# A change to a kernel

A Trainium2 kernel in Tile for eight cores. Each change is traced through the code before it is run; then its result is given, and at the end why.

## The inputs

From the reference program:

~~~python
kernel_name = 'mk_decoder_postln_d1_seqx_r8_10f5de'
~~~

The reference program's inputs, by name, type and shape, before any split over the cores:

~~~text
x: bfloat16 [16, 128, 128]
ctx_1024: bfloat16 [16, 77, 128]
L0_attn_W1: bfloat16 [128, 128]
L0_attn_W2: bfloat16 [128, 128]
L0_attn_W3: bfloat16 [128, 128]
L0_attn_Wo: bfloat16 [128, 128]
L0_xattn_Wq: bfloat16 [128, 128]
L0_ffn_gate_w: bfloat16 [128, 8]
L0_ffn_w1s: bfloat16 [8, 128, 512]
L0_ffn_w2s: bfloat16 [8, 512, 128]
L0_ffn_w3s: bfloat16 [8, 128, 512]
~~~

## The kernel

This version passes the check below. Lines that stand in the diff are not repeated here, as marked.

~~~python
import math
import numpy as np
import ml_dtypes
import concourse.bass as bass
import concourse.tile as tile
from concourse import mybir
from concourse.replica_groups import get_cc_xor_peer_info
BF = mybir.dt.bfloat16
F32 = mybir.dt.float32
HF = mybir.dt.float16
U32 = mybir.dt.uint32
ACTF = mybir.ActivationFunctionType
# ... lines 13 to 39 stand in the diff
    cos, sin = np.cos(fr), np.sin(fr)
    order = np.array([8 * r + c for c in range(8) for r in range(16)])
    cosT, sinT = cos[order].T, sin[order].T
# ... lines 43 to 357 stand in the diff
                k = (rank * ndma) % len(bits)
# ... lines 359 to 366 stand in the diff
~~~

## The check

Each version is built for the chip and then run in the instruction-level simulator with its race detector on. The run must end, and the outputs must be finite and agree with the reference within bounds. A version can fail by a data race, a semaphore race, a deadlock, NaN or inf, wrong values, a read of memory that it has not written, or a refusal by the build. The simulator fills memory that was never written with NaN and refuses most reads of bytes that still belong to an earlier tile. Tile gives a tile its slot at its first write; tiles of one tag take their slots in the order in which the code first writes them, while other ready work may be reordered; a deadlock over slots is found when the kernel is built.

## Change 1, to the kernel above

~~~diff
--- before.py
+++ after.py
@@ -13,27 +13,33 @@
 ALU = mybir.AluOpType
 AX = mybir.AxisListType
 POOL = mybir.EngineType.Pool
+PE = mybir.EngineType.PE
+ACT = mybir.EngineType.Activation
+DVE = mybir.EngineType.DVE
 NB = 2
 S = 128
 D = 128
 LK = 77
 NE = 8
 EPS = 1e-5
-C_ID, C_R, C_TQ, C_TK, C_MK = 0, 128, 384, 512, 640
-C_N = 640 + LK + 1
+C_PM, C_MK, C_BM, C_I16, C_IO = 0, 128, 206, 214, 230
+C_N = 238
 def input_shard_spec():
     cores = ("core_a", "core_b", "hbm")
     return {"x": (cores, None, None), "ctx_1024": (cores, None, None)}
 def _consts():
     t = np.zeros((128, C_N), np.float32)
-    t[:, C_ID:C_ID + 128] = np.eye(128)
     for c in range(8):
-        for d in range(16):
-            t[16 * c + d, C_R + 32 * c + d] = 1.0
-            if d % 2 == 0:
-                t[16 * c + d + 1, C_R + 32 * c + 16 + d] = -1.0
-            else:
-                t[16 * c + d - 1, C_R + 32 * c + 16 + d] = 1.0
+        for r in range(16):
+            t[8 * r + c, C_PM + 16 * c + r] = 1.0
+        t[16 * c:16 * c + 16, C_BM + c] = 1.0
+    for p in range(128):
+        t[p, C_I16 + p % 16] = 1.0
+    t[:, C_IO:C_IO + 8] = np.arange(8)
+    q = np.arange(128)[:, None]
+    k = np.arange(LK)[None, :]
+    t[:, C_MK:C_MK + LK] = np.where(k <= q, 0.0, -1e30)
+    rope = np.zeros((128, 256), np.float32)
     inv = 1.0 / 10000.0 ** (np.arange(0, 16, 2, dtype=np.float32) / 16)
     pos = np.arange(128, dtype=np.float32)
     fr = np.repeat(pos[:, None] * inv[None, :], 2, axis=-1)
@@ -43,315 +49,34 @@
     for g in range(2):
         for blk in range(4):
             rows = slice(64 * g + 16 * blk, 64 * g + 16 * blk + 16)
-            t[rows, C_TQ:C_TQ + 128] = cosT if blk < 2 else sinT
-            t[rows, C_TK:C_TK + 128] = cosT if blk % 2 == 0 else sinT
-    q = np.arange(128)[:, None]
-    k = np.arange(LK)[None, :]
-    t[:, C_MK:C_MK + LK] = np.where(k <= q, 0.0, -1e30)
-    return t
+            rope[rows, 0:128] = cosT if blk < 2 else sinT
+            rope[rows, 128:256] = cosT if blk % 2 == 0 else sinT
+    return t, rope
 def kernel(tc: tile.TileContext, ins: dict, outs: list) -> None:
     nc = tc.nc
     out = outs[0]
-    tab = _consts()
+    tab, rope = _consts()
     cdram = nc.inline_tensor(tab.astype(ml_dtypes.bfloat16), name="ktab")
-    rdram = nc.inline_tensor(tab[:, C_TQ:C_TQ + 256].astype(np.float16), name="krope")
-    bmask = np.zeros((128, 8), np.float32)
-    for c in range(8):
-        bmask[16 * c:16 * c + 16, c] = 1.0
-    i16 = np.zeros((128, 16), np.float32)
-    for p in range(128):
-        i16[p, p % 16] = 1.0
-    small = nc.inline_tensor(
-        np.concatenate([bmask, i16, np.tile(np.arange(8), (128, 1))], 1).astype(ml_dtypes.bfloat16), name="ksmall")
+    rdram = nc.inline_tensor(rope.astype(np.float16), name="krope")
+    recv = nc.dram_tensor("recv", [NB, 8, 128, D], BF)
     import contextlib
     with contextlib.ExitStack() as st:
         sb = st.enter_context(tc.sbuf_pool(name="sb", bufs=1))
         wk = st.enter_context(tc.sbuf_pool(name="wk", bufs=3))
         pp = st.enter_context(tc.tile_pool(name="ps", bufs=1, space=bass.MemoryType.PSUM))
-        def ps(name, shape, bank, dt=F32):
-            return pp.tile(shape, dt, name=name, offset=bank * 2048)
-        nc.scalar.preload_act_table_set("natural_log_exp_and_others")
-        xs = sb.tile([128, NB, D], BF, name="xs")
-        ct = sb.tile([128, C_N], BF, name="ct")
-        rt = sb.tile([128, 256], HF, name="rt")
-        sm = sb.tile([128, 32], BF, name="sm")
-        w1 = sb.tile([128, 128], BF, name="w1")
-        w2 = sb.tile([128, 128], BF, name="w2")
-        w3 = sb.tile([128, 128], BF, name="w3")
-        wo = sb.tile([128, 128], BF, name="wo")
-        wq = sb.tile([128, 128], BF, name="wq")
-        cx = sb.tile([LK, NB, D], BF, name="cx")
-        gw = sb.tile([128, NE], BF, name="gw")
-        fw1 = sb.tile([128, NE, 512], BF, name="fw1")
-        fw3 = sb.tile([128, NE, 512], BF, name="fw3")
-        fw2 = sb.tile([128, NE, 4, 128], BF, name="fw2")
-        nc.sync.dma_start(out=xs[:], in_=ins["x"].rearrange("b s e -> s b e"))
-        nc.scalar.dma_start(out=ct[:], in_=cdram[:])
-        nc.sync.dma_start(out=w1[:], in_=ins["L0_attn_W1"][:, :])
-        nc.gpsimd.dma_start(out=w2[:], in_=ins["L0_attn_W2"][:, :])
-        nc.scalar.dma_start(out=w3[:], in_=ins["L0_attn_W3"][:, :])
-        nc.scalar.dma_start(out=rt[:], in_=rdram[:])
-        nc.sync.dma_start(out=sm[:], in_=small[:])
-        nc.sync.dma_start(out=wo[:], in_=ins["L0_attn_Wo"][:, :])
-        nc.gpsimd.dma_start(out=wq[:], in_=ins["L0_xattn_Wq"][:, :])
-        nc.sync.dma_start(out=cx[:], in_=ins["ctx_1024"].rearrange("b s e -> s b e"))
-        nc.gpsimd.dma_start(out=gw[:], in_=ins["L0_ffn_gate_w"][:, :])
-        w1r = ins["L0_ffn_w1s"].rearrange("e h i -> h e i")
-        w3r = ins["L0_ffn_w3s"].rearrange("e h i -> h e i")
-        w2r = ins["L0_ffn_w2s"].rearrange("e (p j) h -> p e j h", j=4)
-        for lo in (0, 4):
-            nc.sync.dma_start(out=fw1[:, lo:lo + 4], in_=w1r[:, lo:lo + 4])
-            nc.sync.dma_start(out=fw3[:, lo:lo + 4], in_=w3r[:, lo:lo + 4])
-            nc.sync.dma_start(out=fw2[:, lo:lo + 4], in_=w2r[:, lo:lo + 4])
-        recv = sb.tile([128, 8, NB, D], BF, name="recv")
-        mine = sb.tile([128, NB, D], BF, name="mine")
-        nc.gpsimd.memset(recv[:], 0.0)
-        cc_cm = tc.collective(replica_groups=[list(range(8))], shared_outs=[recv[:]], sems=NB)
-        cc = st.enter_context(cc_cm)
-        ident = ct[:, C_ID:C_ID + 128]
-        nm = [sb.tile([128, 2, 64], BF, name=f"nm{b}") for b in range(NB)]
-        vaug = [sb.tile([128, 8, 32], HF, name=f"vaug{b}") for b in range(NB)]
-        vx = sb.tile([LK, NB, D], HF, name="vx")
+        tiles = _loads(tc, nc, ins, sb, cdram, rdram, recv)
+        cc = st.enter_context(tc.collective(replica_groups=[list(range(8))], shared_outs=[recv[:]], sems=NB))
+        with tc.manual_schedule(engines={PE, ACT, DVE, POOL}):
+            mine = _compute(tc, nc, ins, sb, wk, pp, tiles)
         for b in range(NB):
-            nc.gpsimd.memset(nm[b][:], 0.0)
-            nc.gpsimd.memset(vaug[b][:], 1.0)
-        idf = sb.tile([128, 128], F32, name="idf")
-        gwf = sb.tile([128, NE], F32, name="gwf")
-        io8 = sb.tile([128, NE], F32, name="io8")
-        mm = nc.tensor.matmul
-        xT_p = ps("xT_p", [128, NB, 128], 6)
-        for b in range(NB):
-            mm(xT_p[:, b], lhsT=xs[:, b], rhs=ident, start=True, stop=True)
-        xT = sb.tile([128, NB, 128], BF, name="xT")
-        nc.vector.tensor_copy(xT[:], xT_p[:])
-        wcq_p = ps("wcq_p", [128, 8, 2, 2, 16], 7)
-        wck_p = ps("wck_p", [128, 8, 2, 32], 0)
-        R = ct[:, C_R:C_R + 256].rearrange("p (c t d) -> p c t d", c=8, t=2)
-        for t in range(2):
-            mm(wcq_p[:, :, t], lhsT=w1[:], rhs=R[:, :, t].unsqueeze(2).to_broadcast([128, 8, 2, 16]),
-               start=True, stop=True)
-        mm(wck_p[:], lhsT=w2[:], rhs=R.rearrange("p c t d -> p c (t d)").unsqueeze(2).to_broadcast([128, 8, 2, 32]),
-           start=True, stop=True)
-        wc = sb.tile([128, 2, 8, 64], BF, name="wc")
-        nc.scalar.copy(wc[:, 0].rearrange("p c m -> p (c m)"), wcq_p[:].rearrange("p c t u d -> p (c t u d)"))
-        nc.vector.tensor_copy(wc[:, 1].rearrange("p c m -> p (c m)"), wck_p[:].rearrange("p c u m -> p (c u m)"))
-        qs, ks, ST = [], [], []
-        tq = rt[:, 0:128].unsqueeze(1).to_broadcast([128, 4, 128])
-        tk = rt[:, 128:256].unsqueeze(1).to_broadcast([128, 4, 128])
-        for b in range(NB):
-            qk = ps(f"qk{b}", [128, 2, 4, 8, 16], 2 + 2 * b)
-            for w in range(2):
-                for c in range(8):
-                    lt = wc[:, w, c]
-                    for g in range(2):
-                        mm(qk[64 * g:64 * g + 64, w, :, c, :], lhsT=lt, rhs=xT[:, b, 64 * g:64 * g + 64],
-                           start=(c == 0), stop=(c == 7), skip_group_check=True)
-            q = sb.tile([128, 4, 128], HF, name=f"q{b}")
-            k = sb.tile([128, 4, 128], HF, name=f"k{b}")
-            nc.vector.tensor_tensor(q[:].rearrange("p i (r c) -> p i c r", c=8), qk[:, 0],
-                                    tq.rearrange("p i (c r) -> p i c r", c=8), ALU.mult)
-            nc.vector.tensor_tensor(k[:], qk[:, 1].rearrange("p i c r -> p i (c r)"), tk, ALU.mult)
-            qs.append(q)
-            ks.append(k)
-        nmT, E = [], []
-        for b in range(NB):
-            s_p = ps(f"s{b}", [128, 2, 4, 128], 0 if b == 0 else 2)
-            for i in range(4):
-                for g in range(2):
-                    sl = slice(64 * g, 64 * g + 64)
-                    mm(s_p[:, g, i], lhsT=qs[b][sl, i], rhs=ks[b][sl, i], start=True, stop=True)
-            nc.vector.tensor_reduce(nm[b][:, :, 0:4], s_p[:], axis=AX.X, op=ALU.max, negate=True)
-        prep = ps("prep", [128, 4, 128], 6)
-        mm(prep[:, 0], lhsT=w3[:], rhs=ident, start=True, stop=True)
-        mm(prep[:, 1], lhsT=wo[:], rhs=ident, start=True, stop=True)
-        mm(prep[:, 2], lhsT=wq[:], rhs=ident, start=True, stop=True)
-        mm(prep[:, 3], lhsT=wq[:], rhs=wq[:], start=True, stop=True)
-        wT = sb.tile([128, 3, 128], BF, name="wT")
-        G = sb.tile([128, 128], HF, name="G")
-        nc.scalar.copy(wT[:], prep[:, 0:3])
-        nc.scalar.mul(G[:], prep[:, 3], 1.0 / math.sqrt(D))
-        vt_p = ps("vt_p", [128, 256], 7)
-        mm(vt_p[:], lhsT=wT[:, 0], rhs=xT[:].rearrange("p b s -> p (b s)"), start=True, stop=True)
-        vt = sb.tile([128, NB, 8, 16], HF, name="vt")
-        nc.scalar.copy(vt[:].rearrange("p b h r -> p (b h r)"), vt_p[:])
-        vexp = [sb.tile([128, 8, 8, 16], HF, name=f"vexp{b}") for b in range(NB)]
-        for b in range(NB):
-            nc.gpsimd.tensor_tensor(
-                vexp[b][:], vt[:, b].unsqueeze(2).to_broadcast([128, 8, 8, 16]),
-                sm[:, 0:8].unsqueeze(1).unsqueeze(3).to_broadcast([128, 8, 8, 16]), ALU.mult)
-        for b in range(NB):
-            v_p = ps(f"v_p{b}", [128, 8, 16], 7)
-            for h in range(8):
-                mm(v_p[:, h], lhsT=vexp[b][:, h].rearrange("p c r -> p (c r)"), rhs=sm[:, 8:24], start=True, stop=True)
-            nc.scalar.copy(vaug[b][:, :, 0:16], v_p[:])
-        ctx_p = ps("ctx_p", [128, NB, LK], 6)
-        for b in range(NB):
-            mm(ctx_p[:, b], lhsT=cx[:, b], rhs=ct[0:LK, C_ID:C_ID + LK], start=True, stop=True)
-        ctxT = sb.tile([128, NB, LK], BF, name="ctxT")
-        nc.scalar.copy(ctxT[:], ctx_p[:])
-        gc_p = ps("gc_p", [128, NB, LK], 6)
-        mm(gc_p[:], lhsT=G[:], rhs=ctxT[:], start=True, stop=True)
-        GC = sb.tile([128, NB, LK], HF, name="GC")
-        nc.scalar.copy(GC[:], gc_p[:])
-        vx_p = ps("vx_p", [LK, NB, D], 6)
-        for b in range(NB):
-            mm(vx_p[:, b], lhsT=ctxT[:, b], rhs=wT[:, 2], start=True, stop=True)
-        nc.scalar.copy(vx[:], vx_p[:])
-        nc.gpsimd.tensor_copy(idf[:], ident)
-        nc.gpsimd.tensor_copy(gwf[:], gw[:])
-        nc.gpsimd.tensor_copy(io8[:], sm[:, 24:32])
-        for b in range(NB):
-            t_p = ps(f"t{b}", [128, 2, 4, 128], 4 if b == 0 else 0)
-            for i in range(4):
-                for g in range(2):
-                    sl = slice(64 * g, 64 * g + 64)
-                    mm(t_p[:, g, i], lhsT=ks[b][sl, i], rhs=qs[b][sl, i], start=(i == 0), stop=False, skip_group_check=True)
-            nt_p = ps(f"nt_p{b}", [128, 128], 6 + b)
-            mm(nt_p[:], lhsT=nm[b][:].rearrange("p g i -> p (g i)"), rhs=ident, start=True, stop=True)
-            nt = sb.tile([128, 128], BF, name=f"nt{b}")
-            nc.scalar.copy(nt[:], nt_p[:])
-            for i in range(4):
-                for g in range(2):
-                    sl = slice(64 * g, 64 * g + 64)
-                    sel = ct[sl, C_ID + 64 * g + i:C_ID + 64 * g + i + 1].to_broadcast([64, 128])
-                    mm(t_p[:, g, i], lhsT=sel, rhs=nt[sl, :], start=False, stop=True, skip_group_check=True)
-            e = sb.tile([128, 2, 4, 128], HF, name=f"e{b}")
-            nc.scalar.activation(e[:], t_p[:], ACTF.Exp, scale=1.0 / math.sqrt(8.0))
-            E.append(e)
-        def ln_stats(b, src, nm_):
-            s6 = wk.tile([128, 6], F32, name=f"s6{nm_}{b}")
-            mv = wk.tile([128, 2], F32, name=f"mv{nm_}{b}")
-            lg = wk.tile([128, 1], F32, name=f"lg{nm_}{b}")
-            rs = wk.tile([128, 1], F32, name=f"rs{nm_}{b}")
-            nc.vector.bn_stats(s6[:], src)
-            nc.vector.bn_aggr(mv[:], s6[:])
-            nc.scalar.activation(lg[:], mv[:, 1:2], ACTF.Ln, bias=epst[:, 0:1])
-            nc.scalar.activation(rs[:], lg[:], ACTF.Exp, scale=-0.5)
-            return mv, rs
-        epst = sb.tile([128, 1], F32, name="epst")
-        nc.vector.memset(epst[:], EPS)
-        x1f, x1b = [], []
-        for b in range(NB):
-            o_p = ps(f"o_p{b}", [128, 8, 32], 6 + b)
-            for h in range(8):
-                mm(o_p[:, h, 0:17], lhsT=E[b][:, h // 4, h % 4], rhs=vaug[b][:, h, 0:17], start=True, stop=True)
-            ri = wk.tile([128, 8], F32, name=f"ri{b}")
-            nc.vector.reciprocal(ri[:], o_p[:, :, 16])
-            o2 = wk.tile([128, 8, 16], HF, name=f"o2{b}")
-            nc.vector.tensor_tensor(o2[:], o_p[:, :, 0:16], ri[:].unsqueeze(2).to_broadcast([128, 8, 16]), ALU.mult)
-            r_p = ps(f"r_p{b}", [128, 128], 6 + b)
-            mm(r_p[:], lhsT=ident, rhs=xs[:, b], start=True, stop=False)
-            mm(r_p[:], lhsT=wT[:, 1], rhs=o2[:].rearrange("p h d -> p (h d)"), start=False, stop=True)
-            mv, rs = ln_stats(b, r_p[:], "a")
-            xb_ = wk.tile([128, 128], HF, name=f"x1b{b}")
-            nc.vector.tensor_scalar(xb_[:], r_p[:], mv[:, 0:1], rs[:, 0:1], ALU.subtract, ALU.mult)
-            x1b.append(xb_)
-            x1f.append(xb_)
-        x2f = sb.tile([128, NB, D], F32, name="x2f")
-        x2T = sb.tile([128, NB, 128], HF, name="x2T")
-        x2Tf = sb.tile([128, NB, 128], F32, name="x2Tf")
-        for b in range(NB):
-            xt_p = ps(f"x1T_p{b}", [128, 128], 6 + b)
-            mm(xt_p[:], lhsT=x1b[b][:], rhs=ident, start=True, stop=True)
-            x1T = wk.tile([128, 128], HF, name=f"x1T{b}")
-            nc.scalar.copy(x1T[:], xt_p[:])
-            sc_p = ps(f"sc_p{b}", [128, LK], 6 + b)
-            mm(sc_p[:], lhsT=ident, rhs=ct[:, C_MK:C_MK + LK], start=True, stop=False)
-            mm(sc_p[:], lhsT=x1T[:], rhs=GC[:, b], start=False, stop=True)
-            nx = wk.tile([128, 1], F32, name=f"nx{b}")
-            nc.vector.tensor_reduce(nx[:], sc_p[:], axis=AX.X, op=ALU.max, negate=True)
-            pr = wk.tile([128, LK], HF, name=f"pr{b}")
-            sumx = wk.tile([128, 1], F32, name=f"sumx{b}")
-            nc.scalar.activation(pr[:], sc_p[:], ACTF.Exp, bias=nx[:, 0:1], accum_out=sumx[:, 0:1])
-            rx = wk.tile([128, 1], F32, name=f"rx{b}")
-            nc.vector.reciprocal(rx[:], sumx[:])
-            pt_p = ps(f"pt_p{b}", [LK, 128], 6 + b)
-            mm(pt_p[:], lhsT=pr[:], rhs=ident, start=True, stop=True)
-            pT = wk.tile([LK, 128], HF, name=f"pT{b}")
-            nc.scalar.copy(pT[:], pt_p[:])
-            pv_p = ps(f"pv_p{b}", [128, 128], 6 + b)
-            mm(pv_p[:], lhsT=pT[:], rhs=vx[:, b], start=True, stop=True)
-            t2 = wk.tile([128, 128], F32, name=f"t2{b}")
-            nc.vector.scalar_tensor_tensor(t2[:], pv_p[:], rx[:, 0:1], x1f[b][:], ALU.mult, ALU.add)
-            mv, rs = ln_stats(b, t2[:], "b")
-            nc.vector.tensor_scalar(x2f[:, b], t2[:], mv[:, 0:1], rs[:, 0:1], ALU.subtract, ALU.mult)
-            x2t_p = ps(f"x2t_p{b}", [128, 128], 6 + b)
-            nc.tensor.transpose(x2t_p[:], x2f[:, b], idf[:])
-            nc.vector.tensor_copy(x2T[:, b], x2t_p[:])
-            nc.scalar.copy(x2Tf[:, b], x2t_p[:])
-        nc.scalar.preload_act_table_set("silu_and_others")
-        comb = []
-        for b in range(NB):
-            lg_p = ps(f"lg_p{b}", [128, NE], 6 + b)
-            mm(lg_p[:], lhsT=x2Tf[:, b], rhs=gwf[:], start=True, stop=True)
-            lg = wk.tile([128, NE], F32, name=f"lgt{b}")
-            m8 = wk.tile([128, 8], F32, name=f"m8{b}")
-            i8 = wk.tile([128, 8], U32, name=f"i8{b}")
-            i8f = wk.tile([128, 8], F32, name=f"i8f{b}")
-            dd = wk.tile([128, 1], F32, name=f"dd{b}")
-            p1 = wk.tile([128, 2], F32, name=f"p1{b}")
-            ca = wk.tile([128, NE], F32, name=f"ca{b}")
-            cb = wk.tile([128, NE], F32, name=f"cb{b}")
-            cm = wk.tile([128, NE], F32, name=f"cm{b}")
-            nc.vector.tensor_copy(lg[:], lg_p[:])
-            nc.vector.max(m8[:], lg[:])
-            nc.vector.max_index(i8[:], m8[:], lg[:])
-            nc.vector.tensor_copy(i8f[:], i8[:])
-            nc.vector.tensor_tensor(dd[:], m8[:, 0:1], m8[:, 1:2], ALU.subtract)
-            th = wk.tile([128, 1], F32, name=f"th{b}")
-            nc.scalar.activation(th[:], dd[:], ACTF.Tanh, scale=0.5)
-            nc.vector.tensor_scalar(p1[:, 0:1], th[:], 0.5, 0.5, ALU.mult, ALU.add)
-            nc.vector.tensor_scalar(p1[:, 1:2], th[:], -0.5, 0.5, ALU.mult, ALU.add)
-            nc.vector.tensor_scalar(ca[:], io8[:], i8f[:, 0:1], p1[:, 0:1], ALU.is_equal, ALU.mult)
-            nc.vector.tensor_scalar(cb[:], io8[:], i8f[:, 1:2], p1[:, 1:2], ALU.is_equal, ALU.mult)
-            nc.vector.tensor_tensor(cm[:], ca[:], cb[:], ALU.add)
-            comb.append(cm)
-        acc = [x2f[:, b] for b in range(NB)]
-        x2Tm = x2T[:].rearrange("p b s -> p (b s)")
-        pend = []
-        def second(e, hf, it, y_p):
-            for b in range(NB):
-                for j in range(2):
-                    mm(y_p[:, b], lhsT=it[:, j, 128 * b:128 * b + 128], rhs=fw2[:, e, 2 * hf + j],
-                       start=(hf == 0 and b == 0 and j == 0), stop=(hf == 1 and j == 1), skip_group_check=True)
-            if hf == 1:
-                for b in range(NB):
-                    a = wk.tile([128, 128], F32, name=f"acc{b}")
-                    nc.vector.scalar_tensor_tensor(a[:], y_p[:, b], comb[b][:, e:e + 1], acc[b], ALU.mult, ALU.add)
-                    acc[b] = a[:]
-        n = 0
-        y_p = None
-        for e in range(NE):
-            y_p = ps(f"y{e}", [128, NB, 128], 4 + e % 2)
-            for hf in range(2):
-                h1 = ps(f"h1_{e}_{hf}", [128, 2, 256], n % 2)
-                h3 = ps(f"h3_{e}_{hf}", [128, 2, 256], 2 + n % 2)
-                n += 1
-                for j in range(2):
-                    mm(h1[:, j], lhsT=fw1[:, e, 2 * hf + j::4], rhs=x2Tm, start=True, stop=True)
-                for j in range(2):
-                    mm(h3[:, j], lhsT=fw3[:, e, 2 * hf + j::4], rhs=x2Tm, start=True, stop=True)
-                sl = wk.tile([128, 2, 256], BF, name="sl")
-                it = wk.tile([128, 2, 256], BF, name="it")
-                nc.scalar.activation(sl[:], h1[:], ACTF.Silu)
-                nc.vector.tensor_tensor(it[:], h3[:], sl[:], ALU.mult)
-                pend.append((e, hf, it, y_p))
-                if len(pend) > 1:
-                    second(*pend.pop(0))
-        while pend:
-            second(*pend.pop(0))
-        nc.scalar.preload_act_table_set("natural_log_exp_and_others")
-        for b in range(NB):
-            mv, rs = ln_stats(b, acc[b], "c")
-            nc.vector.tensor_scalar(mine[:, b], acc[b], mv[:, 0:1], rs[:, 0:1], ALU.subtract, ALU.mult)
-            nc.sync.dma_start(out=out[b], in_=mine[:, b])
+            nc.scalar.dma_start(out=out[b], in_=mine[:, b])
         ndma = 4
         for arm in tc.SwitchCoreId(engines=[POOL], n=128):
             rank = arm.logical % 8
             if rank == 0:
                 cc.wait_entry_barrier(synchronizes=[recv[:]])
                 for b in range(NB):
-                    cc.wait_inc(cc.sems[b], 7 * ndma, acquire=[recv[:, :, b]])
+                    cc.wait_inc(cc.sems[b], 7 * ndma, acquire=[recv[b]])
             else:
                 peer = get_cc_xor_peer_info(arm.logical, rank)
                 bits = [i for i in range(16) if peer.peer_dma_mask >> i & 1]
@@ -359,8 +84,393 @@
                 use = (bits + bits)[k:k + ndma]
                 mask = sum(1 << i for i in use)
                 for b in range(NB):
-                    cc.remote_dma(recv[:, rank, b], mine[:, b], remote_sem=cc.sems[b],
+                    cc.remote_dma(recv[b, rank], mine[:, b], remote_sem=cc.sems[b],
                                   pid=peer.peer_pid, routing_id=peer.peer_routing_id, dma_engine_mask=mask)
-        orr = out.rearrange("(r b) s h -> b s r h", b=NB)
+        orr = out.rearrange("(r b) (q s) h -> b r q (s h)", b=NB, q=16)
         for b in range(NB):
-            nc.sync.dma_start(out=orr[b][:, 1:8], in_=recv[:, 1:8, b])
+            nc.sync.dma_start(out=orr[b][1:8], in_=recv[b, 1:8].rearrange("r (q s) h -> r q (s h)", q=16))
+def _loads(tc, nc, ins, sb, cdram, rdram, recv):
+    def T(name, shape, dt):
+        return sb.tile(shape, dt, name=name)
+    xs = T("xs", [128, NB, D], BF)
+    ct = T("ct", [128, C_N], BF)
+    rt = T("rt", [128, 256], HF)
+    w1, w2, w3, wo, wq = (T(n, [128, 128], BF) for n in ("w1", "w2", "w3", "wo", "wq"))
+    cx = T("cx", [LK, NB, D], BF)
+    gw = T("gw", [128, NE], BF)
+    fw1 = T("fw1", [128, NE, 512], BF)
+    fw3 = T("fw3", [128, NE, 512], BF)
+    fw2 = T("fw2", [128, NE, 4, 128], BF)
+    ident = T("ident", [128, 128], BF)
+    R = T("R", [128, 8, 2, 16], BF)
+    nm = [T(f"nm{b}", [128, 2, 64], BF) for b in range(NB)]
+    vaug = [T(f"vaug{b}", [128, 8, 32], HF) for b in range(NB)]
+    epst = T("epst", [128, 1], F32)
+    half = T("half", [128, 1], F32)
+    nc.sync.dma_start(out=w1[:], in_=ins["L0_attn_W1"][:, :])
+    nc.scalar.dma_start(out=w2[:], in_=ins["L0_attn_W2"][:, :])
+    nc.sync.dma_start(out=xs[:], in_=ins["x"].rearrange("b s e -> s b e"))
+    nc.scalar.preload_act_table_set("natural_log_exp_and_others")
+    nc.scalar.dma_start(out=w3[:], in_=ins["L0_attn_W3"][:, :])
+    nc.sync.dma_start(out=rt[:], in_=rdram[:])
+    nc.scalar.dma_start(out=ct[:], in_=cdram[:])
+    nc.sync.dma_start(out=cx[:], in_=ins["ctx_1024"].rearrange("b s e -> s b e"))
+    zero = T("zero", [128, 256], BF)
+    nc.vector.memset(zero[:], 0.0)
+    for b in range(NB):
+        nc.sync.dma_start(out=recv[b, 1:8].rearrange("r (q s) h -> (r q) (s h)", q=64)[:, 0:256].rearrange("(j p) f -> p j f", p=64),
+                          in_=zero[0:64].unsqueeze(1).to_broadcast([64, 7, 256]))
+    return xs, ct, rt, w1, w2, w3, wo, wq, cx, gw, fw1, fw3, fw2, ident, R, nm, vaug, epst, half
+def _compute(tc, nc, ins, sb, wk, pp, tiles):
+    mm = nc.tensor.matmul
+    V, A, G_ = nc.vector, nc.scalar, nc.gpsimd
+    def ps(name, shape, bank, dt=F32):
+        return pp.tile(shape, dt, name=name, offset=bank * 2048)
+    def T(name, shape, dt):
+        return sb.tile(shape, dt, name=name)
+    (xs, ct, rt, w1, w2, w3, wo, wq, cx, gw, fw1, fw3, fw2, ident, R, nm, vaug, epst, half) = tiles
+    w1r = ins["L0_ffn_w1s"].rearrange("e h i -> h e i")
+    w3r = ins["L0_ffn_w3s"].rearrange("e h i -> h e i")
+    w2r = ins["L0_ffn_w2s"].rearrange("e (p j) h -> p e j h", j=4)
+    G_.memset(ident[:], 0.0)
+    G_.affine_select(out=ident[:], in_=ident[:], compare_op=ALU.not_equal, fill=1.0, base=0,
+                     pattern=[[-1, 128]], channel_multiplier=1)
+    G_.dma_start(out=wq[:], in_=ins["L0_xattn_Wq"][:, :])
+    G_.dma_start(out=wo[:], in_=ins["L0_attn_Wo"][:, :])
+    G_.dma_start(out=gw[:], in_=ins["L0_ffn_gate_w"][:, :])
+    for lo in (0, 4):
+        nc.sync.dma_start(out=fw1[:, lo:lo + 4], in_=w1r[:, lo:lo + 4])
+        nc.sync.dma_start(out=fw3[:, lo:lo + 4], in_=w3r[:, lo:lo + 4])
+        nc.sync.dma_start(out=fw2[:, lo:lo + 4], in_=w2r[:, lo:lo + 4])
+    V.memset(epst[:], EPS)
+    V.memset(half[:], -0.5)
+    for b in range(NB):
+        V.memset(nm[b][:], 0.0)
+        V.memset(vaug[b][:], 1.0)
+    idv = ident[:].rearrange("p (c d two) -> p c d two", c=8, two=2)
+    R1 = R[:, :, 1].rearrange("p c (d two) -> p c d two", two=2)
+    V.tensor_copy(R[:, :, 0], ident[:].rearrange("p (c d) -> p c d", c=8))
+    V.tensor_scalar(R1[:, :, :, 0], idv[:, :, :, 1], -1.0, None, ALU.mult)
+    V.tensor_copy(R1[:, :, :, 1], idv[:, :, :, 0])
+    wcq_p = ps("wcq_p", [128, 8, 2, 2, 16], 7)
+    wck_p = ps("wck_p", [128, 8, 2, 32], 0)
+    for t in range(2):
+        mm(wcq_p[:, :, t], lhsT=w1[:], rhs=R[:, :, t].unsqueeze(2).to_broadcast([128, 8, 2, 16]),
+           start=True, stop=True)
+    mm(wck_p[:], lhsT=w2[:], rhs=R[:].rearrange("p c t d -> p c (t d)").unsqueeze(2).to_broadcast([128, 8, 2, 32]),
+       start=True, stop=True)
+    xT_p = ps("xT_p", [128, 4, 128], 6)
+    for b in range(NB):
+        mm(xT_p[:, b], lhsT=xs[:, b], rhs=ident[:], start=True, stop=True)
+    mm(xT_p[:, 2], lhsT=w3[:], rhs=ident[:], start=True, stop=True)
+    wc = T("wc", [128, 2, 8, 64], BF)
+    xT = T("xT", [128, NB, 128], BF)
+    w3T = T("w3T", [128, 128], BF)
+    A.copy(wc[:, 0].rearrange("p c m -> p (c m)"), wcq_p[:].rearrange("p c t u d -> p (c t u d)"))
+    V.tensor_copy(wc[:, 1].rearrange("p c m -> p (c m)"), wck_p[:].rearrange("p c u m -> p (c u m)"))
+    A.copy(xT[:], xT_p[:, 0:2])
+    A.copy(w3T[:], xT_p[:, 2])
+    qk = [ps(f"qk{b}", [128, 2, 4, 8, 16], 2 + 2 * b) for b in range(NB)]
+    def proj(b, w):
+        for c in range(8):
+            for g in range(2):
+                mm(qk[b][64 * g:64 * g + 64, w, :, c, :], lhsT=wc[:, w, c], rhs=xT[:, b, 64 * g:64 * g + 64],
+                   start=(c == 0), stop=(c == 7), skip_group_check=True)
+    for w in range(2):
+        proj(0, w)
+    vt_p = ps("vt_p", [128, 512], 7)
+    mm(vt_p[:, 0:256], lhsT=w3T[:], rhs=xT[:].rearrange("p b s -> p (b s)"), start=True, stop=True)
+    for w in range(2):
+        proj(1, w)
+    wst = T("wst", [128, 6], F32)
+    wmv = T("wmv", [128, 2], F32)
+    wqc = T("wqc", [128, 128], HF)
+    V.bn_stats(wst[:], wq[:])
+    V.bn_aggr(wmv[:], wst[:])
+    V.tensor_scalar(wqc[:], wq[:], wmv[:, 0:1], None, ALU.subtract)
+    prep = ps("prep", [128, 3, 128], 6)
+    mm(prep[:, 0], lhsT=wo[:], rhs=ident[:], start=True, stop=True)
+    mm(prep[:, 1], lhsT=wq[:], rhs=ident[:], start=True, stop=True)
+    mm(prep[:, 2], lhsT=wq[:], rhs=wqc[:], start=True, stop=True)
+    ctx_p = vt_p[:, 256:256 + NB * LK].rearrange("p (b k) -> p b k", b=NB)
+    for b in range(NB):
+        mm(ctx_p[:, b], lhsT=cx[:, b], rhs=ident[0:LK, 0:LK], start=True, stop=True)
+    tq = rt[:, 0:128].unsqueeze(1).to_broadcast([128, 4, 128])
+    tk = rt[:, 128:256].unsqueeze(1).to_broadcast([128, 4, 128])
+    qs = [T(f"q{b}", [128, 4, 128], HF) for b in range(NB)]
+    ks = [T(f"k{b}", [128, 4, 128], HF) for b in range(NB)]
+    raw = [[T(f"raw{b}{w}", [128, 4, 128], HF) for w in range(2)] for b in range(NB)]
+    flat = lambda b, w: qk[b][:, w].rearrange("p i c r -> p i (c r)")
+    vt = T("vt", [128, NB, 8, 16], HF)
+    V.tensor_tensor(qs[0][:], flat(0, 0), tq, ALU.mult)
+    A.copy(raw[0][1][:], flat(0, 1))
+    V.tensor_tensor(ks[0][:], raw[0][1][:], tk, ALU.mult)
+    A.copy(vt[:].rearrange("p b h r -> p (b h r)"), vt_p[:, 0:256])
+    for w in range(2):
+        A.copy(raw[1][w][:], flat(1, w))
+    vexp = [T(f"vexp{b}", [128, 8, 8, 16], HF) for b in range(NB)]
+    for b in range(NB):
+        G_.tensor_tensor(
+            vexp[b][:], vt[:, b].unsqueeze(2).to_broadcast([128, 8, 8, 16]),
+            ct[:, C_BM:C_BM + 8].unsqueeze(1).unsqueeze(3).to_broadcast([128, 8, 8, 16]), ALU.mult)
+    s_p = [ps(f"s{b}", [128, 2, 4, 128], 2 * b) for b in range(NB)]
+    def scores(b):
+        for i in range(4):
+            for g in range(2):
+                sl = slice(64 * g, 64 * g + 64)
+                mm(s_p[b][:, g, i], lhsT=qs[b][sl, i], rhs=ks[b][sl, i], start=True, stop=True)
+    def rmax(b, g):
+        V.tensor_reduce(nm[b][:, g, 0:4], s_p[b][:, g], axis=AX.X, op=ALU.max, negate=True)
+    wT = T("wT", [128, 2, 128], BF)
+    Gs = T("Gs", [128, 128], HF)
+    ctxT = T("ctxT", [128, NB, LK], BF)
+    GC = T("GC", [128, NB, LK], HF)
+    vx = T("vx", [LK, NB, D], HF)
+    wop = T("wop", [128, 128], BF)
+    A.copy(ctxT[:], ctx_p)
+    A.copy(wT[:], prep[:, 0:2])
+    A.mul(Gs[:], prep[:, 2], 1.0 / math.sqrt(D))
+    scores(0)
+    V.tensor_tensor(qs[1][:], raw[1][0][:], tq, ALU.mult)
+    rmax(0, 0)
+    V.tensor_tensor(ks[1][:], raw[1][1][:], tk, ALU.mult)
+    rmax(0, 1)
+    t_p = [ps(f"t{b}", [128, 2, 4, 128], 4 if b == 0 else 0) for b in range(NB)]
+    pb = [None, None]
+    nt = [T(f"nt{b}", [128, 128], BF) for b in range(NB)]
+    E = [T(f"e{b}", [128, 2, 4, 128], HF) for b in range(NB)]
+    def scoresT(b):
+        for i in range(4):
+            for g in range(2):
+                sl = slice(64 * g, 64 * g + 64)
+                mm(t_p[b][:, g, i], lhsT=ks[b][sl, i], rhs=qs[b][sl, i], start=(i == 0), stop=False,
+                   skip_group_check=True)
+    def nmT(b, g):
+        sl = slice(64 * g, 64 * g + 64)
+        mm(pb[b][sl, 0:128], lhsT=nm[b][:, g], rhs=ident[:], start=True, stop=True)
+        A.copy(nt[b][sl], pb[b][sl, 0:128])
+    def addmax(b, g):
+        sl = slice(64 * g, 64 * g + 64)
+        for i in range(4):
+            sel = ident[sl, 64 * g + i:64 * g + i + 1].to_broadcast([64, 128])
+            mm(t_p[b][:, g, i], lhsT=sel, rhs=nt[b][sl, :], start=False, stop=True, skip_group_check=True)
+        A.activation(E[b][:, g], t_p[b][:, g], ACTF.Exp, scale=1.0 / math.sqrt(8.0))
+    def vmm(b):
+        for h in range(8):
+            mm(pb[b][:, 128 + 16 * h:144 + 16 * h], lhsT=vexp[b][:, h].rearrange("p c r -> p (c r)"),
+               rhs=ct[:, C_I16:C_I16 + 16], start=True, stop=True)
+        A.copy(vaug[b][:, :, 0:16], pb[b][:, 128:256].rearrange("p (h d) -> p h d", h=8))
+    pb[0] = ps("pb0", [128, 512], 6)
+    scores(1)
+    scoresT(0)
+    nmT(0, 0)
+    gc_p = vt_p[:, 0:NB * LK].rearrange("p (b k) -> p b k", b=NB)
+    mm(gc_p, lhsT=Gs[:], rhs=ctxT[:], start=True, stop=True)
+    mm(vt_p[:, 256:384], lhsT=ct[:, C_PM:C_PM + 128], rhs=wT[:, 0], start=True, stop=True)
+    addmax(0, 0)
+    A.copy(GC[:], gc_p)
+    A.copy(wop[:], vt_p[:, 256:384])
+    nmT(0, 1)
+    rmax(1, 0)
+    rmax(1, 1)
+    addmax(0, 1)
+    vmm(0)
+    for b in range(NB):
+        mm(vt_p[0:LK, 128 * b:128 * b + 128], lhsT=ctxT[:, b], rhs=wT[:, 1], start=True, stop=True)
+    A.copy(vx[:], vt_p[0:LK, 0:256].rearrange("p (b d) -> p b d", b=NB))
+    pb[1] = ps("pb1", [128, 512], 7)
+    scoresT(1)
+    for g in range(2):
+        nmT(1, g)
+    pa = [ps(f"pa{b}", [128, 512], 2 + b) for b in range(NB)]
+    x2b = [T(f"x2b{b}", [128, 128], HF) for b in range(NB)]
+    x2T = T("x2T", [128, NB, 128], HF)
+    comb = [T(f"cm{b}", [128, NE], F32) for b in range(NB)]
+    def chain(b):
+        o_p = pb[b][:, 256:512].rearrange("p (h d) -> p h d", h=8)
+        tl = lambda n, shape, dt: T(f"{n}{b}", shape, dt)
+        z, zT_p = pa[b][:, 0:128], pa[b][:, 128:256]
+        sc = pb[b][:, 0:LK]
+        for h in range(8):
+            mm(o_p[:, h, 0:17], lhsT=E[b][:, h // 4, h % 4], rhs=vaug[b][:, h, 0:17], start=True, stop=True)
+        mm(z, lhsT=ident[:], rhs=xs[:, b], start=True, stop=False, skip_group_check=True)
+        mm(zT_p, lhsT=xs[:, b], rhs=ident[:], start=False, stop=False, skip_group_check=True)
+        mm(sc, lhsT=ident[:], rhs=ct[:, C_MK:C_MK + LK], start=True, stop=False)
+        yield
+        ri = tl("ri", [128, 8], F32)
+        o2 = tl("o2", [128, 128], HF)
+        V.reciprocal(ri[:], o_p[:, :, 16])
+        V.tensor_tensor(o2[:].rearrange("p (h d) -> p h d", h=8), o_p[:, :, 0:16],
+                        ri[:].unsqueeze(2).to_broadcast([128, 8, 16]), ALU.mult)
+        yield
+        zT = tl("zT", [128, 128], HF)
+        mm(zT_p, lhsT=o2[:], rhs=wop[:], start=False, stop=True, skip_group_check=True)
+        mm(z, lhsT=wop[:], rhs=o2[:], start=False, stop=True, skip_group_check=True)
+        A.copy(zT[:], zT_p)
+        s6, mv, lg, rs = (tl("sa", [128, 6], F32), tl("ma", [128, 2], F32), tl("la", [128, 1], F32),
+                          tl("ra", [128, 1], F32))
+        V.bn_stats(s6[:], z)
+        V.bn_aggr(mv[:], s6[:])
+        yield
+        mm(sc, lhsT=zT[:], rhs=GC[:, b], start=False, stop=True)
+        A.activation(lg[:], mv[:, 1:2], ACTF.Ln, bias=epst[:, 0:1])
+        A.activation(rs[:], lg[:], ACTF.Exp, scale=-0.5)
+        yield
+        mx = tl("mx", [128, 1], F32)
+        nx = tl("nx", [128, 1], F32)
+        V.tensor_reduce(mx[:], sc, axis=AX.X, op=ALU.max, negate=True)
+        V.tensor_tensor(nx[:], mx[:], rs[:], ALU.mult)
+        yield
+        pr = tl("pr", [128, LK], HF)
+        sumx = tl("sumx", [128, 1], F32)
+        A.activation(pr[:], sc, ACTF.Exp, bias=nx[:, 0:1], scale=rs[:, 0:1], accum_out=sumx[:, 0:1])
+        x1 = tl("x1", [128, 128], F32)
+        V.tensor_scalar(x1[:], z, mv[:, 0:1], rs[:, 0:1], ALU.subtract, ALU.mult)
+        yield
+        rx = tl("rx", [128, 1], F32)
+        pt_p = pb[b][0:LK, 128:256]
+        pT = tl("pT", [LK, 128], HF)
+        mm(pt_p, lhsT=pr[:], rhs=ident[:], start=True, stop=True)
+        V.reciprocal(rx[:], sumx[:])
+        A.copy(pT[:], pt_p)
+        yield
+        pv = pa[b][:, 256:384]
+        t2 = tl("t2", [128, 128], F32)
+        mm(pv, lhsT=pT[:], rhs=vx[:, b], start=True, stop=True)
+        V.scalar_tensor_tensor(t2[:], pv, rx[:, 0:1], x1[:], ALU.mult, ALU.add)
+        yield
+        s6, mv, lg, rs = (tl("sb", [128, 6], F32), tl("mb", [128, 2], F32), tl("lb", [128, 1], F32),
+                          tl("rb", [128, 1], F32))
+        V.bn_stats(s6[:], t2[:])
+        V.bn_aggr(mv[:], s6[:])
+        yield
+        A.activation(lg[:], mv[:, 1:2], ACTF.Ln, bias=epst[:, 0:1])
+        A.activation(rs[:], lg[:], ACTF.Exp, scale=-0.5)
+        yield
+        V.tensor_scalar(x2b[b][:], t2[:], mv[:, 0:1], rs[:, 0:1], ALU.subtract, ALU.mult)
+        yield
+        x2_p = pb[b][:, 256:384]
+        mm(x2_p, lhsT=x2b[b][:], rhs=ident[:], start=True, stop=True)
+        yield
+        if b == NB - 1:
+            A.preload_act_table_set("silu_and_others")
+        A.copy(x2T[:, b], x2_p)
+        yield
+    c0, c1 = chain(0), chain(1)
+    next(c0)
+    next(c0)
+    addmax(1, 0)
+    next(c0)
+    addmax(1, 1)
+    vmm(1)
+    next(c1)
+    done = object()
+    live = [c0, c1]
+    while live:
+        for c in list(live):
+            if next(c, done) is done:
+                live.remove(c)
+    def router(b):
+        lg_p = pb[b][:, 384:392]
+        mm(lg_p, lhsT=x2T[:, b], rhs=gw[:], start=True, stop=True)
+        tl = lambda n, shape, dt=F32: T(f"{n}{b}", shape, dt)
+        lg, m8, i8, i8f = tl("lgt", [128, NE]), tl("m8", [128, 8]), tl("i8", [128, 8], U32), tl("i8f", [128, 8])
+        dd, th, p1, ca, cb = tl("dd", [128, 1]), tl("th", [128, 1]), tl("p1", [128, 2]), tl("ca", [128, NE]), tl("cb", [128, NE])
+        io8 = tl("io8", [128, NE])
+        G_.tensor_copy(io8[:], ct[:, C_IO:C_IO + 8])
+        V.tensor_copy(lg[:], lg_p)
+        V.max(m8[:], lg[:])
+        V.max_index(i8[:], m8[:], lg[:])
+        G_.tensor_tensor(dd[:], m8[:, 0:1], m8[:, 1:2], ALU.subtract)
+        A.activation(th[:], dd[:], ACTF.Tanh, scale=0.5)
+        G_.tensor_copy(i8f[:], i8[:])
+        G_.tensor_scalar(p1[:, 0:1], th[:], 0.5, 0.5, ALU.mult, ALU.add)
+        G_.tensor_scalar(p1[:, 1:2], th[:], -0.5, 0.5, ALU.mult, ALU.add)
+        G_.tensor_scalar(ca[:], io8[:], i8f[:, 0:1], p1[:, 0:1], ALU.is_equal, ALU.mult)
+        G_.tensor_scalar(cb[:], io8[:], i8f[:, 1:2], p1[:, 1:2], ALU.is_equal, ALU.mult)
+        G_.tensor_tensor(comb[b][:], ca[:], cb[:], ALU.add)
+    mine = T("mine", [128, NB, D], BF)
+    acc = [x2b[b][:] for b in range(NB)]
+    units = ([(0, (0,)), (1, (0,)), (0, (1,)), (1, (1,))] + [(e, (0, 1)) for e in range(2, 6)]
+             + [(6, (0,)), (7, (0,)), (6, (1,)), (7, (1,))])
+    n = 0
+    def first(e, bs):
+        nonlocal n
+        nb = len(bs)
+        rhs = x2T[:, bs[0]:bs[0] + nb].rearrange("p b s -> p (b s)")
+        per = 4 // nb
+        its = []
+        for c0 in range(0, 4, per):
+            h1 = ps(f"h1_{n}", [128, per, 128 * nb], n % 2)
+            h3 = ps(f"h3_{n}", [128, per, 128 * nb], 4 + n % 2)
+            n += 1
+            for j in range(per):
+                mm(h1[:, j], lhsT=fw1[:, e, c0 + j::4], rhs=rhs, start=True, stop=True)
+            for j in range(per):
+                mm(h3[:, j], lhsT=fw3[:, e, c0 + j::4], rhs=rhs, start=True, stop=True)
+            sl = wk.tile([128, per, 128 * nb], BF, name="sl")
+            it = wk.tile([128, per, 128 * nb], BF, name="it")
+            A.activation(sl[:], h1[:], ACTF.Silu)
+            V.tensor_tensor(it[:], h3[:], sl[:], ALU.mult)
+            its.append(it)
+            yield its, per
+    def second(e, bs, its, per, y_p, part):
+        nb = len(bs)
+        for k in range(nb):
+            for j in range(per):
+                mm(y_p[:, k], lhsT=its[part][:, j, 128 * k:128 * k + 128], rhs=fw2[:, e, part * per + j],
+                   start=(part == 0 and k == 0 and j == 0), stop=(part == 4 // per - 1 and j == per - 1),
+                   skip_group_check=True)
+    def evac(u, e, bs, y_p):
+        tail = e == 7 or (e == 6 and bs == (1,))
+        if tail:
+            for k, b in enumerate(bs):
+                a = wk.tile([128, 128], F32, name=f"acc{b}")
+                V.scalar_tensor_tensor(a[:], y_p[:, k], comb[b][:, e:e + 1], acc[b], ALU.mult, ALU.add)
+                acc[b] = a[:]
+            return
+        for k, b in enumerate(bs):
+            ysc = wk.tile([128, 128], F32, name=f"ysc{b}")
+            a = wk.tile([128, 128], F32, name=f"acc{b}")
+            A.activation(ysc[:], y_p[:, k], ACTF.Identity, scale=comb[b][:, e:e + 1])
+            G_.tensor_tensor(a[:], acc[b], ysc[:], ALU.add)
+            acc[b] = a[:]
+    def ln3_stats(b):
+        s6, mv, ve, rs = (T(f"sc{b}", [128, 6], F32), T(f"mc{b}", [128, 2], F32), T(f"vc{b}", [128, 1], F32),
+                          T(f"rc{b}", [128, 1], F32))
+        V.bn_stats(s6[:], acc[b])
+        V.bn_aggr(mv[:], s6[:])
+        if b == 0:
+            G_.tensor_scalar(ve[:], mv[:, 1:2], EPS, 1.0, ALU.add, ALU.mult)
+            G_.tensor_tensor(rs[:], ve[:], half[:], ALU.pow)
+        else:
+            A.activation(ve[:], mv[:, 1:2], ACTF.Ln, bias=epst[:, 0:1])
+            A.activation(rs[:], ve[:], ACTF.Exp, scale=-0.5)
+        return mv, rs
+    def ln3_norm(b, mv, rs):
+        V.tensor_scalar(mine[:, b], acc[b], mv[:, 0:1], rs[:, 0:1], ALU.subtract, ALU.mult)
+    router(0)
+    pend = []
+    stats0 = None
+    for u, (e, bs) in enumerate(units):
+        y_p = ps(f"y{u}", [128, len(bs), 128], 2 + u % 2)
+        part = 0
+        for its, per in first(e, bs):
+            pend.append((u, e, bs, list(its), per, y_p, part))
+            part += 1
+            if len(pend) > 1:
+                u_, e_, bs_, its_, per_, y_, part_ = pend.pop(0)
+                second(e_, bs_, its_, per_, y_, part_)
+                if part_ == 4 // per_ - 1:
+                    evac(u_, e_, bs_, y_)
+                    if (e_, bs_) == (7, (0,)):
+                        stats0 = ln3_stats(0)
+        if u == 1:
+            router(1)
+    A.preload_act_table_set("natural_log_exp_and_others")
+    u_, e_, bs_, its_, per_, y_, part_ = pend.pop(0)
+    ln3_norm(0, *stats0)
+    second(e_, bs_, its_, per_, y_, part_)
+    evac(u_, e_, bs_, y_)
+    ln3_norm(1, *ln3_stats(1))
+    return mine
~~~

### Trace

1. Hunks in order.
 - The constants are repacked: `C_PM, C_MK, C_BM, C_I16, C_IO = 0, 128, 206, 214, 230`, `C_N = 238`, and the rope table becomes separate.
 - `recv` moves from SBUF to DRAM as `[NB, 8, 128, D]`, zero-filled by two SP DMAs.
 - The body is split into `_loads` and `_compute`; the latter runs under `manual_schedule` for PE, ACT, DVE and Pool.
 - PSUM tiles become whole-bank tiles with column views: `vt_p` and `pb1` in bank 7, `xT_p`, `prep` and `pb0` in 6, `pa0`/`pa1` in 2/3, `h1` in 0/1, `h3` in 4/5, `y` in 2/3.
 - The tail sends `mine` into `recv[b, rank]`; semaphore counts and DMA masks stay.

2. Constants. PM is 0..127, mask 128..204, BM 206..213, I16 214..229, IO 230..237, so nothing overlaps. `ident` comes from `memset` and then `affine_select` with `not_equal`, `fill=1.0`, pattern −1 and multiplier 1: one where p − j = 0. In `R`, an even d must have −1 at row 16c+d+1, and `idv[..., 1]` times −1 gives that; an odd d takes `idv[..., 0]`, +1 at row 16c+d−1. Both equal the old table.

3. Does query permutation break attention? `qs` now stays in (c r) order, the same order as `tq`. The output rows `o2` are therefore at 16c+r. `lhsT=ct[:, C_PM:...]`, `rhs=wT[:, 0]` puts row 8r+c of Wo-transposed at row 16c+r. The contraction in `mm(z, lhsT=wop[:], rhs=o2[:])` runs over that index, so the sum is unchanged, and `zT_p` is its transpose.

4. Does scoring on un-normalised z change the values? `wqc` has zero mean along each row, so the columns of GC sum to zero over features and the mean of z drops out. The scale `rs` enters in `scale=rs[:, 0:1]`, and `nx = -max * rs`, with rs positive. Masked entries become a large finite negative and exponentiate to 0; row 0 keeps key 0. Algebra agrees.

5. PSUM ownership, taken in trace order, since in-order engines can deadlock if an old tile is used after its successor's first write.
 - Bank 7: `wcq_p` is last read by the copy to `wc[:, 0]`, then `vt_p`; its last read is `A.copy(vx[:], ...)`, and `pb1` is first written by `nmT(1, 0)` after that.
 - Bank 6: `xT_p`, `prep` (last read by `A.mul(Gs...)`), then `pb0` at `nmT(0, 0)`.
 - Banks 2,3: `qk0` read by `qs[0]` and `raw[0][1]`, then `s1`, last read by `rmax(1, 1)`, then `pa0`/`pa1`, then `y`.
 - Banks 4,5: `qk1` copied to `raw[1]`, then `t0`, then `h3`. Banks 0,1: `wck_p`, `s0`, `t1`, `h1`.
 Each old tile's last use is traced before the next first write, so no slot cycle appears.

6. Written bits. The Trainium skill's PSUM page says a first matmul clears bits across the bank in the written quadrants. Is any open sum cleared? In `pa[b]`, z opens with `start=True`; `zT_p` follows with `start=False` on cleared columns and overwrites; both then accumulate. `pv` opens only after x1 has read z. In `pb[b]`, `sc` opens after the eight `o_p` writes, and the next start there is `pt_p`, which needs `pr` from the finished `sc`. `vmm(1)` and `nmT(1, g)` precede `next(c1)`. In `t_p`, only i=0 starts in each g bank and no other group uses it before `addmax`. No open group is lost.

7. Row tiles: `scores`, `scoresT` and `addmax` use 64-row halves, but g also selects the bank, so two row tiles never share one. `nmT` writes 64-partition column halves matching g. PE writes beside ACT reads in `vt_p` are same-bank pairs that Tile serializes.

8. Reads before writes in the generators. Before the live loop c0 has run three stages and c1 one. `next(c0)` first needs E[0] and `vaug[0]`: `addmax(0, 1)` and `vmm(0)` precede. c1 starts after `addmax(1, 1)` and `vmm(1)`. The silu preload sits in c1's last stage, after every Exp; Tanh and Silu come later. The last preload returns before the Ln and Exp of b=1.

9. Experts by hand. u=0 has nb=1, per=4, one part, `h1_0` [128,4,128], one bank. `pend` pops at u=1, writing y0 in bank 2, then evac with `comb[0]`. u=2 holds b=1; its evac happens in u=3, after `router(1)` at u=1. u=4 has per=2 and parts 0,1; weights use `c0 + j` and `fw2[..., part * per + j]`, the same index. y4 shares bank 2 with y2, whose evac came in u=3. At u=10 the evac of (7,(0,)) finishes acc[0] and stats0 follows. The remaining entry (7,(1,)) drains after the loop, on DVE. `it` has three slots against at most two live.

10. Engine legality. Pool operands are all SBUF (`ysc`, `acc`, `m8`, `mv`, `ct`). Each new DVE operation has at most one PSUM tensor. ACT `Identity` is a filler function of every set. Does Pool take `G_.tensor_tensor(rs[:], ve[:], half[:], ALU.pow)`? The Trainium skill does not say; operands are F32 and `half` is written by `V.memset(half[:], -0.5)`. Nothing printed refuses it, though it remains open as a builder matter.

11. Router precision: x2 is rounded to fp16 before the gate, where fp32 was used. A near tie could flip an expert, but q, k, E and x1 were already fp16, with errors of similar size. No visible value fault.

12. DRAM `recv`. The zero view is 7·64 rows of 256, so slots 1..7 are filled; slot 0 is neither written nor read. On rank 0 the collective's entry barrier covers the fill against remote writes, and `wait_inc(..., acquire=[recv[b]])` covers the output read. Other ranks copy zeros, with the fill ordered as an ordinary dependency. Seven senders times 4 increments give 28 = `7 * ndma`. `orr[b][1:8]` is [7,16,1024] on both sides and is disjoint from `out[b]`.

13. Weighing. No fault was reached. The riskiest new access is the DRAM exchange through `recv`, closed by the entry barrier and `acquire=[recv[b]]`; next come the Pool `pow` and dependency tracking of the raw DRAM tensor. The version should pass.

Verdict before the run: it passes the check (chance of passing: 75 in 100).

### Result

The version passed the check.

## Why change 1 passed

A near version produced NaN or inf:

~~~text
concourse.bass_interp.WorkerFailure: Worker process crashed during simulation: 6 (exit code 1)
Worker 6 raised bass_rust.NonfiniteError: recv has 114688 nan elements, 100%
~~~

From that version to this one (the hunks that bear on the fault; one other is left out):

~~~diff
--- before.py
+++ after.py
@@ -65,7 +65,8 @@
         wk = st.enter_context(tc.sbuf_pool(name="wk", bufs=3))
         pp = st.enter_context(tc.tile_pool(name="ps", bufs=1, space=bass.MemoryType.PSUM))
+        tiles = _loads(tc, nc, ins, sb, cdram, rdram, recv)
         cc = st.enter_context(tc.collective(replica_groups=[list(range(8))], shared_outs=[recv[:]], sems=NB))
         with tc.manual_schedule(engines={PE, ACT, DVE, POOL}):
-            mine = _compute(tc, nc, ins, out, sb, wk, pp, cdram, rdram)
+            mine = _compute(tc, nc, ins, sb, wk, pp, tiles)
         for b in range(NB):
             nc.scalar.dma_start(out=out[b], in_=mine[:, b])
@@ -112,11 +109,25 @@
     half = T("half", [128, 1], F32)
     nc.sync.dma_start(out=w1[:], in_=ins["L0_attn_W1"][:, :])
-    A.dma_start(out=w2[:], in_=ins["L0_attn_W2"][:, :])
+    nc.scalar.dma_start(out=w2[:], in_=ins["L0_attn_W2"][:, :])
     nc.sync.dma_start(out=xs[:], in_=ins["x"].rearrange("b s e -> s b e"))
-    A.preload_act_table_set("natural_log_exp_and_others")
-    A.dma_start(out=w3[:], in_=ins["L0_attn_W3"][:, :])
+    nc.scalar.preload_act_table_set("natural_log_exp_and_others")
+    nc.scalar.dma_start(out=w3[:], in_=ins["L0_attn_W3"][:, :])
     nc.sync.dma_start(out=rt[:], in_=rdram[:])
-    A.dma_start(out=ct[:], in_=cdram[:])
+    nc.scalar.dma_start(out=ct[:], in_=cdram[:])
     nc.sync.dma_start(out=cx[:], in_=ins["ctx_1024"].rearrange("b s e -> s b e"))
+    zero = T("zero", [128, 256], BF)
+    nc.vector.memset(zero[:], 0.0)
+    for b in range(NB):
+        nc.sync.dma_start(out=recv[b, 1:8].rearrange("r (q s) h -> (r q) (s h)", q=64)[:, 0:256].rearrange("(j p) f -> p j f", p=64),
+                          in_=zero[0:64].unsqueeze(1).to_broadcast([64, 7, 256]))
+    return xs, ct, rt, w1, w2, w3, wo, wq, cx, gw, fw1, fw3, fw2, ident, R, nm, vaug, epst, half
+def _compute(tc, nc, ins, sb, wk, pp, tiles):
+    mm = nc.tensor.matmul
+    V, A, G_ = nc.vector, nc.scalar, nc.gpsimd
+    def ps(name, shape, bank, dt=F32):
+        return pp.tile(shape, dt, name=name, offset=bank * 2048)
+    def T(name, shape, dt):
+        return sb.tile(shape, dt, name=name)
+    (xs, ct, rt, w1, w2, w3, wo, wq, cx, gw, fw1, fw3, fw2, ident, R, nm, vaug, epst, half) = tiles
     w1r = ins["L0_ffn_w1s"].rearrange("e h i -> h e i")
     w3r = ins["L0_ffn_w3s"].rearrange("e h i -> h e i")
~~~

The easiest place to break was the exchange buffer after `recv` became a DRAM tensor. Only rank 0 receives, yet every core runs `nc.sync.dma_start(out=orr[b][1:8], in_=recv[b, 1:8]...)`. On the other seven nothing from a peer ever fills those slots, and the earlier `nc.gpsimd.memset(recv[:], 0.0)` is gone.

The line that keeps it right is the fill in `_loads`. `q=64` gives 7·64 = 448 rows of 256, and the `[64, 7, 256]` view writes 114688 elements, all of `recv[b, 1:8]` for each `b`. The printed fill leaves slot 0 alone, which this copy does not read.

The near version had no such fill. Its message, "recv has 114688 nan elements, 100%" on worker 6, matches 7·128·128: one batch's slice, entirely unwritten. Worker 6 is likely one of the non-receiving ranks. The rule comes from the stated check: the simulator fills memory that was never written with NaN.

`tiles = _loads(...)` also stands before the collective is opened. On rank 0, with the fill before that opening, the collective's entry barrier separates the fill from the peers' writes, and `acquire=[recv[b]]` makes the later read wait for 28. What happens with the fill placed after the barrier was not run.

On a chip. No chip run of this version is shown, and a pass in the simulator leaves that open.

The trace in hindsight. Step 12 decided it: it recounted the fill, saw that slots 1 to 7 are written and that the other ranks copy zeros. Step 13 credits the entry barrier and `acquire=[recv[b]]` for the risk; those order rank 0's exchange, while the near run shows that the fill is what the other ranks depend on. The result settles, for the build and the simulator, two open doubts: the Pool `pow` in step 10 and the tracking of the raw DRAM tensor in step 13. Step 11's error size ("errors of similar size") was an estimate, and only the bounds of this check settle it.

To carry over. When a receive buffer moves to DRAM and only one rank receives, check that every element the common output copy reads is first written on the ranks that receive nothing, and that such a fill, where the receiving rank runs it too, stands before the collective is opened.
